# A change to a kernel

A Trainium2 kernel in raw Bass. Each change is traced through the code before it is run; then its result is given, and at the end why.

## The inputs

From the reference program:

~~~python
kernel_name = 'mk_xattn_ffn_d4_seqx_r4_1aedd6'
~~~

The reference program's inputs, by name, type and shape:

~~~text
x: float32 [4, 512, 256]
ctx_512: float32 [4, 512, 128]
L0_xattn_Wk: float32 [256, 256]
L0_xattn_bk: float32 [256]
L0_xattn_Wq: float32 [256, 256]
L0_xattn_bq: float32 [256]
L0_xattn_Wv: float32 [256, 256]
L0_xattn_bv: float32 [256]
L0_xattn_Wck: float32 [128, 256]
L0_xattn_bck: float32 [256]
L0_xattn_Wcq: float32 [256, 256]
L0_xattn_bcq: float32 [256]
L0_xattn_Wcv: float32 [128, 256]
L0_xattn_bcv: float32 [256]
L0_xattn_Wp: float32 [256, 256]
L0_xattn_bp: float32 [256]
L0_ffn_W1: float32 [1024, 256]
L0_ffn_b1: float32 [1024]
L0_ffn_W2: float32 [256, 1024]
L0_ffn_b2: float32 [256]
L1_xattn_Wq: float32 [256, 256]
L1_xattn_bq: float32 [256]
L1_xattn_Wk: float32 [128, 256]
L1_xattn_bk: float32 [256]
L1_xattn_Wv: float32 [128, 256]
L1_xattn_bv: float32 [256]
L1_xattn_Wo: float32 [256, 256]
L1_xattn_bo: float32 [256]
L1_ffn_W1: float32 [1024, 256]
L1_ffn_b1: float32 [1024]
L1_ffn_W2: float32 [256, 1024]
L1_ffn_b2: float32 [256]
L1_ffn_scale: float32 []
L2_xattn_ln1_g: float32 [256]
L2_xattn_ln1_b: float32 [256]
L2_xattn_ln2_g: float32 [256]
L2_xattn_ln2_b: float32 [256]
L2_xattn_a1_wq: float32 [16, 256, 32]
L2_xattn_a1_wk: float32 [16, 256, 32]
L2_xattn_a1_wv: float32 [16, 256, 32]
L2_xattn_a1_li1_w: float32 [512, 256]
L2_xattn_a1_li1_b: float32 [256]
L2_xattn_a1_lnx_g: float32 [256]
L2_xattn_a1_lnx_b: float32 [256]
L2_xattn_a1_lny_g: float32 [256]
L2_xattn_a1_lny_b: float32 [256]
L2_xattn_a1_ln3_g: float32 [256]
L2_xattn_a1_ln3_b: float32 [256]
L2_xattn_a1_li2_w: float32 [256, 1024]
L2_xattn_a1_li2_b: float32 [1024]
L2_xattn_a1_li3_w: float32 [1024, 256]
L2_xattn_a1_li3_b: float32 [256]
L2_xattn_a2_wq: float32 [16, 256, 32]
L2_xattn_a2_wk: float32 [16, 128, 32]
L2_xattn_a2_wv: float32 [16, 128, 32]
L2_xattn_a2_li1_w: float32 [512, 256]
L2_xattn_a2_li1_b: float32 [256]
L2_xattn_a2_lnx_g: float32 [256]
L2_xattn_a2_lnx_b: float32 [256]
L2_xattn_a2_lny_g: float32 [128]
L2_xattn_a2_lny_b: float32 [128]
L2_xattn_a2_ln3_g: float32 [256]
L2_xattn_a2_ln3_b: float32 [256]
L2_xattn_a2_li2_w: float32 [256, 1024]
L2_xattn_a2_li2_b: float32 [1024]
L2_xattn_a2_li3_w: float32 [1024, 256]
L2_xattn_a2_li3_b: float32 [256]
L2_ffn_w1_w: float32 [1024, 256]
L2_ffn_w1_s: float32 [1024]
L2_ffn_w2_w: float32 [1024, 256]
L2_ffn_w2_s: float32 [1024]
L2_ffn_h1_w: float32 [1024, 1024]
L2_ffn_h1_s: float32 [1024]
L2_ffn_h2_w: float32 [1024, 1024]
L2_ffn_h2_s: float32 [1024]
L2_ffn_w3_w: float32 [256, 1024]
L2_ffn_w3_s: float32 [256]
L3_xattn_Wq: float32 [256, 256]
L3_xattn_Wkv: float32 [512, 128]
L3_xattn_Wo: float32 [256, 256]
L3_ffn_gate_w: float32 [1024, 256]
L3_ffn_up_w: float32 [1024, 256]
L3_ffn_down_w: float32 [256, 1024]
L3_ffn_s_in: float32 [1]
L3_ffn_s_in_down: float32 [1]
~~~

## The kernel

This version passes the check below. Parts that the changes do not touch are left out, as marked.

~~~python
from collections import namedtuple
from contextlib import ExitStack
import numpy as np
import concourse.bass as bass
from concourse import mybir
P = 128
B, S, C, CC = 4, 512, 256, 128
HEADS = 16
NT = B * S // P
TB = S // P
KC = C // P
FF = 4 * C
KF = FF // P
# ... lines 14 to 26 left out
        self.sem, self.step, self.value = ctx.enter_context(nc.semaphore(name)), step, 0
    def due(self):
        self.value += self.step
        return Event(self, self.value)
class Lane:
    def __init__(self, engine, own=None):
        self.engine, self.own, self.seen = engine, own, {}
        self.latest, self.odd = None, 0
    def wait_ge(self, *events):
        for event in events:
            if event is not None and self.seen.get(event.by, 0) < event.value:
                self.seen[event.by] = event.value
                self.engine.wait_ge(event.by.sem, event.value)
class Banks:
    def __init__(self, aps):
        self.aps, self.free, self.n = aps, [None] * len(aps), 0
    def take(self):
        i = self.n % len(self.aps)
        self.n += 1
        return i, self.aps[i]
# ... lines 47 to 63 left out
Smax = namedtuple("Smax", "at un s qt tile after mm mx_after done")
Scores = namedtuple("Scores", "smax logits")
MaxRows = namedtuple("MaxRows", "at un after done")
TurnRows = namedtuple("TurnRows", "at un bank after mm")
RowsOut = namedtuple("RowsOut", "at un bank dst after copied spill landing spill_read")
ReadMaxRows = namedtuple("ReadMaxRows", "at un spill after landing")
Logits = namedtuple("Logits", "at un s kt tile after mm pb exp_after exp i_d diag_free diag")
# ... lines 71 to 76 stand in the diff
ProjectOut = namedtuple("ProjectOut", "ot n t bank after mm weight")
Residual = namedtuple("Residual", "bank dst src after done")
Hidden = namedtuple("Hidden", "bank weight src ks m after mm func out bias act_after done")
Output = namedtuple("Output", "bank h weight t at after mm dst add_after done")
Hidden3 = namedtuple("Hidden3", "bank terms after mm t t_free bias gelu copier high low high_after split")
Output3 = namedtuple("Output3", "bank terms after mm dst at add_after done")
Ternary = namedtuple("Ternary", "i w T th scratch after abs_done bank bank_free mm done")
SplitWeight = namedtuple("SplitWeight", "src high low after copied done")
# ... lines 85 to 102 left out
        self.n, self.b, self.j, self.job, self.u, self.last = n, b, j, job, u, last
        self.buf, self.stacked, self.smax, self.m_in, self.raw_out = None, [], None, None, []
class Stage:
    pass
def build_program(nc, dram, out):
    ctx = ExitStack()
    with ctx:
        def sb(scope, name, shape, dt=F32):
            return scope.enter_context(nc.sbuf_tensor(name, shape, dt))
        signals = {}
        def due(name):
            if name not in signals:
                signals[name] = Signal(nc, ctx, name)
            return signals[name].due()
        def sem(event):
            return event.by.sem
# ... lines 119 to 121 left out
        def landing(queue="sync", n=1):
            slot = slots[queue][n_dma[queue] % len(slots[queue])]
            n_dma[queue] += 1
            before = Event(slot, slot.value) if slot.value else None
            slot.value += slot.step * n
            return Landing(before, Event(slot, slot.value))
        plan = []
        add = plan.append
# ... lines 130 to 132 left out
        def load(dst, src, after=()):
# ... lines 134 to 139 left out
        bank_o = ctx.enter_context(nc.psum_tensor("bank_o", [P, 512], F32))
# ... lines 141 to 154 left out
        ones = sb(ctx, "ones", [P, P])
# ... lines 156 to 173 left out
        def add_rows(dst, row, after, op=ALU.add):
# ... lines 175 to 180 left out
        def turn(tiles, after, evac, dst, dst_low=None, affine=None, temp=None, evac_after=(), ring=None):
# ... lines 182 to 200 left out
        def norm_transposed(tile_of, ready, evac, width=C, gate=None, batches=range(B)):
# ... lines 202 to 204 left out
            for b in batches:
# ... lines 206 to 209 left out
                mine = []
# ... lines 211 to 217 left out
        class LazyNorm:
# ... lines 219 to 223 left out
            def steps(self, b, ring, more=()):
                state = {}
                def normal():
                    state["n"] = normalise([(xn[:, 0, i, :], X[:, TB * b + i, :], TB * b + i) for i in range(TB)],
                                           [self.e_stats[b], xn_free[0]])
                    if self.bias is not None:
                        row, e_row = self.bias
# ... lines 231 to 237 left out
        def make_stacks(tag, scope, D):
# ... lines 239 to 252 left out
            st.part, st.q_of, st.slots, st.K = P // 2, 2, st.H // 2, 3 * D
            st.QS = [sb(scope, f"{tag}_QS{i}", [P, st.slots, S], F32R) for i in range(st.n)]
            st.KS = [sb(scope, f"{tag}_KS{i}", [P, st.slots, S], F32R) for i in range(st.n)]
            st.ready = [due("stack_ones_pool" if i else "stack_ones_vector") for i in range(st.n)]
            st.v_ones = due("value_ones_made")
            add(StackInit(st, st.ready, st.v_ones))
            return st
        def attention(tag, scope, D, jobs, project, st, norm=None):
# ... lines 261 to 285 stand in the diff
                at.R = st.q_of * 2 * st.slots
                at.mT = sb(scope, f"{tag}_mT", [at.R, S], F32R)
            def scratch(name, shape, n):
                return [nc.dram_tensor(f"{tag}_spill_{name}{i}", shape, F32, kind="Internal").ap() for i in range(n)]
# ... lines 290 to 298 stand in the diff
            misc.free = [ALL.free[7]]
            units = []
            for b in range(B):
                for j, job in enumerate(jobs):
                    for u in range(NU):
                        un = Unit(len(units), b, j, job, u, j == len(jobs) - 1 and u == NU - 1)
                        un.buf = un.n % st.n
                        un.n_parts = 2 if D == 16 else 4
                        units.append(un)
            V_free, v_ready, n_v = [None, None], {}, [0]
            OT_free, OT_ready = [None], [None] * NU
# ... lines 310 to 318 stand in the diff
                if n:
                    delayed.append((tick[0] + n, step))
                else:
                    step()
            def run_due(gapped=True, chore=True):
                due_now = [d for d in delayed if d[0] <= tick[0]]
                for d in due_now:
                    delayed.remove(d)
                    d[1]()
                if chores and chore and (not gapped or tick[0] - last_chore[0] >= gap):
                    last_chore[0] = tick[0]
                    chores.pop(0)()
                tick[0] += 1
# ... lines 332 to 360 left out
            def read_stack(un, which, written):
# ... lines 362 to 364 left out
                at_ = landing(n=3 * st.q_of)
# ... lines 366 to 389 left out
            def smax(un, s, qt):
                m = un.n % 2
                i_t, tile = tiles.take()
# ... lines 393 to 404 left out
            def turn_max_rows(un, e):
                i_bank, bank = misc.take()
                mm, copied = due("rows_turned"), due("rows_copied")
# ... lines 408 to 420 left out
            def read_max_rows(un, written):
                in_l = landing(n=st.q_of)
                add(ReadMaxRows(at, un, max_dram[un.n % 3], [written, stack_done.get(un.n - st.n)], in_l))
                un.m_in = max_in[un.n] = in_l.done
            def key_tiles(mode):
                return [3, 2, 1, 0] if mode == "upper" else [0, 1, 2, 3]
            def probabilities(un, s, kt, fed):
                assert un.m_in is not None, (tag, un.n, tick[0], len(chores), delayed)
# ... lines 429 to 442 stand in the diff
                    if step in together:
                        add(Scores(step, logits))
                    else:
                        add(Scores(step, None))
                    add(step)
                if not together:
                    add(Scores(None, logits))
# ... lines 450 to 455 stand in the diff
                mm = due("attended")
                first, last = place == 0, place == TB - 1
# ... lines 458 to 464 stand in the diff
                values_left[un.b * len(jobs) + un.j] -= 1
                if last:
                    copy_group(un, g, mm)
# ... lines 468 to 474 stand in the diff
                un.raw_out.append(at_.done)
                if g == n_groups - 1:
                    later(1 + after_dma, lambda: sums_in(un))
            def sums_in(un):
                i, at_ = un.n % 2, landing("gpsimd")
                add(SumsIn(at, un, rec[i], den_dram[un.n % 3], [*un.raw_out, rec_free[i]], at_))
                den_read[un.n] = at_.done
                later(1 + after_dma, lambda: inverse(un, i, at_.done))
            def inverse(un, i, e):
                done, at_ = due("sums_inverted"), landing("gpsimd")
                add(Inverse(at, un, rec[i], [e], done, rec_dram[un.n % 3], rec_read.get(un.n - 3), at_))
                rec_free[i] = at_.done
                later(1 + after_dma, lambda: unit_in(un, at_.done))
            def unit_in(un, e):
                k = un.n % n_back
                at_ = landing("gpsimd", n=2)
                add(UnitIn(at, un, back[k], raw_dram[un.n % 3], rec_dram[un.n % 3], [e, *un.raw_out, back_free[k]], at_))
                raw_read[un.n] = rec_read[un.n] = at_.done
                later(2 + after_dma, lambda: divide(un, k, at_.done))
            def divide(un, k, e):
# ... lines 495 to 504 stand in the diff
                for _ in range(most):
                    if n_max[0] < min(upto, len(flat)):
                        un = flat[n_max[0]][0]
                        if len(un.stacked) == un.n_parts:
                            fed.append(smax(*flat[n_max[0]]))
# ... lines 510 to 534 left out
            for un in units:
                new = value_steps(units[un.n + 2]) if un.n + 2 < len(units) else []
                after = prepare(units[un.n + st.n]) if un.n + st.n < len(units) else []
                if D == 16:
                    new, after = new + after, []
                prep_at = at_tick + max(0, unit_ticks - 2 - gap * len(new))
                for g in range(n_groups):
                    for place, kt in enumerate(key_tiles(un.job["mode"])):
                        parts = []
# ... lines 544 to 554 stand in the diff
                finished.add(un.n)
                chores += after
            while pending:
                pending.pop(0)()
            run_all()
        def project_into(dst, Wo, src=None):
# ... lines 561 to 618 left out
        def three_passes(stationary, moving, ks, parts=ALL_TERMS):
            return [(stationary(a, k), moving(b, k)) for k in range(ks) for a, b in parts]
        def split_ffn(scope, tag, src, dst, bias, W1, b1, W2, make_w, affine=None, exact=False):
# ... lines 622 to 638 left out
            def turned(b, e_n):
                events = []
                for k in range(KC):
                    tiles = [xn[:, b % 2, i, k * P:(k + 1) * P] for i in range(TB)]
# ... lines 643 to 700 left out
        def L0_ffn(scope):
# ... lines 702 to 704 left out
            scratch = sb(scope, "L0f_scratch", [P, 2, KC * FF])
# ... lines 706 to 737 left out
        def L1_ffn(scope):
            W1, W2 = sb(scope, "L1f_W1", [P, KC, FF]), sb(scope, "L1f_W2", [P, KF, C])
            b1, b2 = sb(scope, "L1f_b1", [P, KF]), sb(scope, "L1f_b2", [P, C])
            scale = sb(scope, "L1f_scale", [P, 1])
# ... lines 742 to 821 left out
        def L2_attention(scope, a, Y):
# ... lines 823 to 846 left out
            if a == "a1":
                xt = norm_x(Y, both, ready=Y_ready)
                kt = xt
            else:
                with ExitStack() as inner:
                    tok = sb(inner, "L2_ctx_tok", [P, NT, CC])
                    e_in = load(tok[:, :, :], dram["ctx_512"].rearrange("b (t p) c -> p (b t) c", p=P))
                    kt = norm_transposed(lambda t: tok[:, t, :], lambda t: e_in, to_k, width=CC)
# ... lines 855 to 858 left out
            def project(b, *more):
                later = more[-1]
# ... lines 861 to 895 left out
        def L2_ffn(scope):
            parts = ("high", "low")
            act = [{w: sb(scope, f"L2g_act{i}_{w}", [P, 2, KF, S], F32R) for w in parts} for i in range(2)]
            xs = {w: act[1][w][:, :, 0:KC, :] for w in parts}
            raw = [sb(scope, f"L2g_raw{i}", [P, KF, P]) for i in range(2)]
# ... lines 901 to 908 left out
            e_load, e_split, raw_free, block_free = {}, {}, [None, None], [None, None]
# ... lines 910 to 935 left out
            def layer(src, ks, e_src, dst, e_free, scale, what):
                for m in range(KF):
# ... lines 938 to 948 left out
                    for b2, (i_bank, bank, e_g) in enumerate(banks):
# ... lines 950 to 960 left out
                        copied, done = due("hidden_acted"), due("hidden_halves")
# ... lines 962 to 1024 left out
        def L3_ffn(scope):
# ... lines 1026 to 1059 left out
            def transposed(s, qo, pieces, dst, after, copy_after=()):
                for i in range(0, len(pieces), 4):
                    part = pieces[i:i + 4]
# ... lines 1063 to 1164 left out
        def tensor_program(pe):
# ... lines 1166 to 1170 left out
            for s in plan:
# ... lines 1172 to 1180 left out
                elif kind is ProjectStack:
                    src, ks, _ = s.un.job[s.which + "src"](s.un.b)
# ... lines 1183 to 1186 left out
                elif kind is ProjectValues:
                    src, ks, _ = s.un.job["ksrc"](s.un.b)
# ... lines 1189 to 1195 left out
                elif kind is Scores and (s.smax or s.logits).at.D == 32:
# ... lines 1197 to 1200 left out
                    for i, (q, k) in enumerate((("high", "high"), ("high", "low"), ("low", "high"))):
                        if m is not None:
                            Q, K = m.at.st.Q[m.un.buf][q], m.at.st.K[m.un.buf][k]
# ... lines 1204 to 1209 left out
                        if l is not None:
                            Q, K = l.at.st.Q[l.un.buf][q], l.at.st.K[l.un.buf][k]
# ... lines 1212 to 1220 left out
                elif kind is Scores:
                    if s.smax is not None:
                        m = s.smax
                        st, causal = m.at.st, m.un.job["mode"] == "causal"
# ... lines 1225 to 1235 left out
                    if s.logits is not None:
                        x = s.logits
                        st, causal = x.at.st, x.un.job["mode"] == "causal"
# ... lines 1239 to 1258 left out
                elif kind is Values:
                    mode, st = s.un.job["mode"], s.at.st
                    V, k0 = st.V[s.i_v], P * s.kt
                    pe.wait_ge(*s.after)
                    if mode == "upper":
                        cuts = [(0, k0, False), (k0, k0 + P, True)] if s.kt else [(k0, k0 + P, True)]
                    else:
                        cuts = [(k0 if mode == "causal" else 0, S, False)]
                    heads = [(p, c) for p in range(len(s.parts)) for c in range(2)]
# ... lines 1268 to 1282 stand in the diff
                    for i in range(2):
                        at = slice((s.t + i) * P, (s.t + i + 1) * P)
                        mm = accumulate(s.bank[:, i * C:(i + 1) * C],
                                        [(s.ot[:, u, at], s.weight[:, u, :]) for u in range(s.n)])
                    mm.then_inc(sem(s.mm), 1)
# ... lines 1288 to 1326 left out
        def vector_program(dve):
            e, step = dve.engine, own["vector"]
            for s in plan:
# ... lines 1330 to 1333 left out
                elif kind is Stats:
# ... lines 1335 to 1346 left out
                    e.reciprocal(w, y).then_inc(step.sem, 1)
                    dve.wait_ge(step.due())
                    e.tensor_tensor(y, w, w, ALU.mult).then_inc(step.sem, 1)
                    dve.wait_ge(step.due())
                    e.tensor_tensor(y, y, v, ALU.mult).then_inc(step.sem, 1)
                    dve.wait_ge(step.due())
                    e.tensor_scalar(y, y, -0.5, 1.5, ALU.mult, ALU.add).then_inc(step.sem, 1)
                    dve.wait_ge(step.due())
                    e.tensor_tensor(rstd[:, s.t0:s.t1], w, y, ALU.mult).then_inc(sem(s.done), 1)
# ... lines 1356 to 1387 left out
                elif kind is ValuesOut and s.un.job["bv"] is not None:
                    D = s.at.D
# ... lines 1390 to 1401 left out
                elif kind is MaxRows:
# ... lines 1403 to 1405 left out
                        high, low = rows[:, :, :, 0], rows[:, :, :, 1]
                    else:
                        mx, mneg = s.at.mx[s.un.n % 2][:, :, :, :], s.at.mneg[s.un.n % 2]
                        high, low = mneg[:, :, :, 0, :], mneg[:, :, :, 1, :]
                    dve.wait_ge(*s.after)
# ... lines 1411 to 1416 stand in the diff
                elif kind is Residual:
                    dve.wait_ge(*s.after)
                    e.tensor_tensor(s.dst, s.src, s.bank.rearrange("p (t c) -> p t c", c=C), ALU.add).then_inc(sem(s.done), 1)
                elif kind is Ternary:
                    th, i = s.th, s.i
                    s0, s1 = s.scratch[:, 0, :], s.scratch[:, 1, :]
# ... lines 1423 to 1429 left out
                    e.tensor_scalar(th[:, i, 3:4], th[:, i, 0:1], -0.5, None, ALU.mult).then_inc(step.sem, 1)
# ... lines 1431 to 1446 left out
                elif kind is SplitWeight:
                    dve.wait_ge(s.copied)
                    e.tensor_tensor(s.low, s.src, s.high.bitcast(F32), ALU.subtract).then_inc(sem(s.done), 1)
                elif kind is Adapt:
                    dve.wait_ge(*s.after)
                    e.tensor_scalar(s.odd[:, :, :], s.odd_cols, s.scale[:, 0:1], None,
                                    ALU.mult).then_inc(signals["odd_ready"].sem, 1)
# ... lines 1454 to 1462 left out
                    for m in range(1, KF, 2):
# ... lines 1464 to 1467 left out
                        e.tensor_tensor(tm.rearrange("p (i q) -> p i q", i=4), ev, od, ALU.mult).then_inc(step.sem, 1)
# ... lines 1469 to 1475 left out
                elif kind is SplitBlock:
                    dve.wait_ge(*s.after)
                    if s.row is not None:
                        flat = s.raw.rearrange("p k n -> p (k n)")
                        dve.wait_ge(*s.row_after)
                        e.tensor_tensor(flat, flat, s.row, ALU.mult).then_inc(signals["rows_scaled"].sem, 1)
                    dve.wait_ge(s.copied)
                    e.tensor_tensor(s.low, s.raw, s.high.bitcast(F32), ALU.subtract).then_inc(sem(s.done), 1)
                elif kind is HiddenTile:
                    if s.up is not None:
                        dve.wait_ge(s.acted, *s.up_after)
                        e.scalar_tensor_tensor(out=s.h, in0=s.up, scalar=s.up_scale, in1=s.h, op0=ALU.mult,
                                               op1=ALU.mult).then_inc(sem(s.gated), 1)
                    dve.wait_ge(s.copied)
# ... lines 1490 to 1493 left out
                elif kind is WeightScale:
# ... lines 1495 to 1497 left out
                    e.reciprocal(g, c).then_inc(step.sem, 1)
                    dve.wait_ge(step.due())
                    e.tensor_scalar(g, g, FP8_MAX * FP4_MAX, None, ALU.mult).then_inc(step.sem, 1)
                    dve.wait_ge(step.due())
                    e.tensor_tensor(c, g, s.col[:, s.s_in:s.s_in + 1], ALU.mult).then_inc(step.sem, 1)
                    dve.wait_ge(step.due())
                    e.reciprocal(al, c).then_inc(sem(s.done), 1)
                elif kind is Quantise:
                    nb = s.n // BLOCK
                    am, sc8, M, inv, e8 = (q4.small[s.s][:, i, 0:nb] for i in range(5))
# ... lines 1508 to 1511 left out
                    e.tensor_scalar(am, am, 1.0 / FP4_MAX, s.gs, ALU.mult, ALU.mult).then_inc(step.sem, 1)
# ... lines 1513 to 1518 left out
                    e.tensor_scalar(M, e8, 2.0 ** -6, RNE / 8, ALU.max, ALU.mult).then_inc(step.sem, 1)
# ... lines 1520 to 1524 left out
                    e.tensor_scalar(inv, sc8, 2.0 ** -10, None, ALU.max).then_inc(step.sem, 1)
                    dve.wait_ge(step.due())
                    e.reciprocal(inv, inv).then_inc(step.sem, 1)
                    dve.wait_ge(step.due())
                    e.tensor_scalar(inv, inv, s.gs, 1.0 + 2.0 ** -22, ALU.mult, ALU.mult).then_inc(sem(s.inv), 1)
                elif kind is RoundFp4:
# ... lines 1531 to 1537 left out
                    e.tensor_scalar(mm, mm, 1.0, RNE / 2, ALU.max, ALU.mult).then_inc(step.sem, 1)
# ... lines 1539 to 1542 left out
                elif kind is GateUp:
                    dve.wait_ge(s.mm_u, s.silu)
                    e.scalar_tensor_tensor(out=s.hid, in0=s.bank_u, scalar=s.alpha_u, in1=s.hid, op0=ALU.mult,
                                           op1=ALU.mult).then_inc(sem(s.done), 1)
# ... lines 1547 to 1552 left out
        def scalar_program(act):
            e = act.engine
            for s in plan:
# ... lines 1556 to 1562 left out
                elif kind is Turn and s.evac not in ("vector", "affine_vector", "both_vector"):
                    act.wait_ge(s.mm, *s.evac_after)
                    if s.evac == "scalar":
                        e.activation(s.dst, s.bank, ACT.Copy).then_inc(sem(s.done), 1)
                    elif s.evac == "split":
                        e.activation(s.dst, s.bank, ACT.Copy).then_inc(sem(s.mid), 1)
# ... lines 1569 to 1584 left out
                elif kind is ValuesOut and s.un.job["bv"] is None:
                    D = s.at.D
                    act.wait_ge(*s.after)
                    e.activation(s.at.st.V[s.i_v][:, s.t0:s.t0 + s.n, :, 0:D],
                                 s.bank[:, 0:s.n * HEADS * D].rearrange("p (t h d) -> p t h d", t=s.n, d=D),
                                 ACT.Copy).then_inc(sem(s.done), 1)
                elif kind is RowsOut:
                    act.wait_ge(*s.after)
                    e.activation(s.dst, s.bank, ACT.Copy).then_inc(sem(s.copied), 1)
                elif kind is Logits:
                    q0 = P * s.kt if s.un.job["mode"] == "causal" else 0
# ... lines 1596 to 1601 stand in the diff
                elif kind is Ternary:
                    act.wait_ge(*s.after)
                    e.activation(s.scratch[:, 0, :], s.w, ACT.Abs,
                                 accum_out=s.th[:, s.i, 0:1]).then_inc(sem(s.abs_done), 1)
                elif kind is Hidden3:
                    act.wait_ge(*s.t_free)
                    e.activation(s.t, s.bank, ACT.Gelu, bias=s.bias).then_inc(sem(s.gelu), 1)
                    if s.copier == "scalar":
                        act.wait_ge(s.gelu, *s.high_after)
                        e.activation(s.high, s.t, ACT.Copy).then_inc(sem(s.gelu), 1)
                elif kind is SplitWeight:
                    act.wait_ge(*s.after)
                    e.activation(s.high, s.src, ACT.Copy).then_inc(sem(s.copied), 1)
                elif kind is Keep:
                    act.wait_ge(*s.after)
                    e.activation(s.dst, s.src, ACT.Copy).then_inc(sem(s.done), 1)
                elif kind is PickEven:
                    act.wait_ge(*s.copy_after)
                    e.activation(s.dst, s.bank, ACT.Copy).then_inc(sem(s.done), 1)
# ... lines 1621 to 1623 left out
                elif kind is SplitBlock:
# ... lines 1625 to 1629 left out
                    e.activation(s.high, s.raw, ACT.Copy).then_inc(sem(s.copied), 1)
                elif kind is HiddenTile:
                    act.wait_ge(*s.after)
                    e.activation(s.h, s.bank, s.func, scale=s.scale).then_inc(sem(s.acted), 1)
                    act.wait_ge(s.acted, s.gated, *s.copy_after)
                    e.activation(s.high, s.h, ACT.Copy).then_inc(sem(s.copied), 1)
                elif kind is Turn16:
                    n = len(s.pieces) * P
                    act.wait_ge(s.mm, *s.copy_after)
                    e.activation(s.dst, s.bank[:, 0:n].rearrange("p (j n) -> p j n", n=P),
                                 ACT.Copy).then_inc(sem(s.done), 1)
                elif kind is GateUp:
                    act.wait_ge(s.mm_g, *s.hid_after)
                    e.activation(s.hid, s.bank_g, ACT.Silu, scale=s.alpha_g).then_inc(sem(s.silu), 1)
        def gpsimd_program(pool):
            e, step = pool.engine, own["gpsimd"]
            for s in plan:
# ... lines 1647 to 1668 left out
                elif kind is AddRows:
                    pool.wait_ge(pool.latest, *s.after)
# ... lines 1671 to 1673 left out
                elif kind is AddTiles:
                    pool.wait_ge(pool.latest, *s.after)
                    e.tensor_tensor(s.dst, s.dst, s.src, ALU.add).then_inc(sem(s.done), 1)
                    pool.latest = s.done
                elif kind is RowsInit:
                    pool.wait_ge(pool.latest)
# ... lines 1680 to 1683 left out
                elif kind is StackInit:
                    st = s.st
                    pool.wait_ge(pool.latest)
                    for i in range(1, st.n):
                        for r in range(st.part - 32, P, st.part):
                            pool.wait_ge(pool.latest)
# ... lines 1690 to 1695 left out
                    if s.v_ones is not None:
                        pool.wait_ge(pool.latest)
# ... lines 1698 to 1700 left out
                elif kind is Logits and s.diag is not None:
                    pool.wait_ge(pool.latest, s.exp, s.diag_free)
                    e.tensor_tensor(s.at.diag[s.i_d][:, :, :], s.at.Pr[s.pb][:, :, P * s.kt:P * s.kt + P],
                                    after_q[:, :].unsqueeze(1).to_broadcast([P, 2, P]), ALU.mult).then_inc(sem(s.diag), 1)
                    pool.latest = s.diag
                elif kind is StackHalves:
                    pool.wait_ge(pool.latest, s.e_full, s.hi, *s.after)
# ... lines 1708 to 1714 stand in the diff
                    e.dma_start(s.raw_dram[s.g], s.raw).then_inc(sem(s.landing.done), 16)
                    e.dma_start(s.den_dram[heads * s.g:heads * s.g + heads],
                                s.raw[D:P:2 * D, :]).then_inc(sem(s.landing.done), 16)
                elif kind is SumsIn:
                    pool.wait_ge(s.landing.before, *s.after)
                    e.dma_start(s.rec[:, :], s.den_dram.rearrange("h (i f) -> (h i) f", f=s.at.st.H * S // P)).then_inc(
                        sem(s.landing.done), 16)
                elif kind is Inverse:
                    pool.wait_ge(s.landing.before, s.done, s.out_after)
                    e.dma_start(s.rec_dram.rearrange("h (i f) -> (h i) f", f=s.at.st.H * S // P), s.rec[:, :]).then_inc(
                        sem(s.landing.done), 16)
                elif kind is UnitIn:
                    D, H = s.at.D, s.at.st.H
                    pool.wait_ge(s.landing.before, *s.after)
                    e.dma_start(s.back[:, 0, :], s.raw_dram.rearrange("g (j r) n -> (g j) r n", r=2 * D)[:, 0:D, :]).then_inc(
                        sem(s.landing.done), 16)
                    e.dma_start(s.back[:, 1, :], s.rec_dram.unsqueeze(1).to_broadcast([H, D, S])).then_inc(
                        sem(s.landing.done), 16)
                elif kind is Divide:
                    pool.wait_ge(pool.latest, *s.after)
                    if s.first:
                        e.tensor_tensor(s.ot, s.back[:, 0, :], s.back[:, 1, :], ALU.mult).then_inc(sem(s.done), 1)
                    else:
                        e.tensor_tensor(s.back[:, 0, :], s.back[:, 0, :], s.back[:, 1, :],
                                        ALU.mult).then_inc(step.sem, 1)
                        pool.wait_ge(step.due())
                        e.tensor_tensor(s.ot, s.ot, s.back[:, 0, :], ALU.add).then_inc(sem(s.done), 1)
                    pool.latest = s.done
                elif kind is PickInit:
                    pool.wait_ge(pool.latest)
# ... lines 1745 to 1750 left out
                elif kind is Adapt:
                    pool.odd += 1
                    pool.wait_ge(pool.latest, Event(signals["odd_ready"], pool.odd), *s.after)
                    for m in range(0, KF, 2):
# ... lines 1755 to 1758 left out
                        e.tensor_tensor(tm.rearrange("p (i q) -> p i q", i=4), ev, od, ALU.mult).then_inc(step.sem, 1)
# ... lines 1760 to 1766 left out
                elif kind is WeightScale:
                    c, g = s.col[:, 3 * s.i:3 * s.i + 1], s.col[:, 3 * s.i + 1:3 * s.i + 2]
                    pool.wait_ge(pool.latest, s.maxed)
                    e.partition_all_reduce(c, g, P, RED.max).then_inc(sem(s.reduced), 1)
                    pool.latest = s.reduced
                elif kind is Quantise:
                    nb = s.n // BLOCK
                    blocks = lambda a: a.rearrange("p (n k) -> p n k", k=BLOCK)
                    pool.wait_ge(pool.latest, s.inv)
                    e.tensor_tensor(blocks(q4.y[s.s][:, 0:s.n]), blocks(s.src),
                                    q4.small[s.s][:, 3, 0:nb].unsqueeze(2).to_broadcast([P, nb, BLOCK]),
                                    ALU.mult).then_inc(sem(s.scaled), 1)
                    pool.latest = s.scaled
                elif kind is RoundFp4:
                    nb = s.n // BLOCK
                    blocks = lambda a: a.rearrange("p (n k) -> p n k", k=BLOCK)
                    pool.wait_ge(pool.latest, s.rounded, s.q_free)
                    e.tensor_tensor(blocks(q4.qq[s.s][:, 0:s.n]), blocks(q4.y[s.s][:, 0:s.n]),
                                    q4.small[s.s][:, 1, 0:nb].unsqueeze(2).to_broadcast([P, nb, BLOCK]),
                                    ALU.mult).then_inc(sem(s.done), 1)
                    pool.latest = s.done
        def sync_program(sp):
            e = sp.engine
            for s in plan:
# ... lines 1791 to 1801 left out
                elif kind is ReadStack:
# ... lines 1803 to 1805 left out
                    for r, part in enumerate((0, 0, 1) if s.which == "q" else (0, 1, 0)):
                        halves = s.spill[part].rearrange("(s q d) n -> q d s n", q=st.q_of, d=D)
                        for q in range(st.q_of):
                            row = st.part * q + D * r
                            e.dma_start(stack[row:row + D, :, :].bitcast(F32), halves[q]).then_inc(sem(s.landing.done), 16)
                elif kind is RowsOut and s.landing is not None:
                    sp.wait_ge(s.landing.before, s.copied, s.spill_read)
                    e.dma_start(s.spill, s.dst.bitcast(F32)).then_inc(sem(s.landing.done), 16)
                elif kind is ReadMaxRows:
# ... lines 1815 to 1817 left out
                    for q in range(st.q_of):
                        row = st.part * q + st.K
# ... lines 1820 to 1865 left out
~~~

## The check

Each version is built for the chip and then run in the instruction-level simulator with its race detector on. The run must end, and the outputs must be finite and agree with the reference within bounds. A version can fail by a data race, a semaphore race, a deadlock, NaN or inf, wrong values, a read of memory that it has not written, or a refusal by the build. The simulator fills memory that was never written with NaN and refuses most reads of bytes that still belong to an earlier tile. The race detector takes semaphore waits and drains, with what follows from them, as order. Queue order serves between TensorE's matmuls and transposes, except in the row-tile case below; on another engine it does not order a compute instruction's write after an earlier compute instruction's read, whatever the distance. It also counts as data races, when nothing orders them, two engines on one PSUM bank and 32-partition quadrant, reads included; two matmuls from different row tiles of one tiling mode into one bank and quadrant; and two Pool instructions in which different Q7 cores both read or both write the same 16 partitions, the cores being counted from each operand's start partition. A wait on an engine's compute instruction covers its earlier compute instructions. Most reads of SBUF or PSUM bytes last written under another tensor's name are refused, padding included.

## Change 1, to the kernel above

~~~diff
--- before.py
+++ after.py
@@ -71,6 +71,11 @@
 Values = namedtuple("Values", "at un g kt first last parts i_v after mm")
 CopyGroup = namedtuple("CopyGroup", "at un g raw after done raw_dram den_dram out_after landing")
 SumsIn = namedtuple("SumsIn", "at un rec den_dram after landing")
+SumTiles = namedtuple("SumTiles", "engine dst a b after done")
+SumKeys = namedtuple("SumKeys", "sums bank after mm")
+SumsOut = namedtuple("SumsOut", "dst bank after done")
+InvertPart = namedtuple("InvertPart", "part after done")
+Scale = namedtuple("Scale", "ot raw inverse after done")
 Inverse = namedtuple("Inverse", "at un rec after done rec_dram out_after landing")
 UnitIn = namedtuple("UnitIn", "at un back raw_dram rec_dram after landing")
 Divide = namedtuple("Divide", "at un back ot first after done")
@@ -261,25 +266,30 @@
             H, NU = st.H, HEADS // st.H
             at = Stage()
             at.st, at.D, at.scale = st, D, float(1.0 / np.sqrt(D))
-            at.GP = 2 if D == 16 else 1
+            at.GP = 2
             n_pairs, n_groups = H // 2, H // 2 // at.GP
             unit_ticks = n_pairs * TB
-            lead = unit_ticks + (6 if D == 16 else 4)
-            lag, gap, after_mm, after_dma = (1, 2, 1, 2) if D == 16 else (2, 1, 0, 1)
+            lead = unit_ticks + (6 if D == 16 else 5)
+            lag, gap, after_mm, after_dma = (1, 2, 1, 2) if D == 16 else (1, 1, 0, 1)
             upper = jobs[0]["mode"] == "upper"
+            any_tick = D == 32 or jobs[0]["mode"] == "causal"
             if D == 16:
                 at.hi = [sb(scope, f"{tag}_hi{i}", [P, S], F32R) for i in range(2)]
                 at.lo = [sb(scope, f"{tag}_lo{i}", [P, S], F32R) for i in range(2)]
             at.full = ([sb(scope, f"{tag}_full{i}", [P, S])[:, :] for i in range(2)] if D == 16 else
                        [xn[:, 0, 2 * i:2 * i + 2, :].rearrange("p t c -> p (t c)") for i in range(2)])
-            NP_ = 6
+            NP_ = 6 if D == 16 or upper else 7
             at.Pr = [sb(scope, f"{tag}_P{i}", [P, 2, S]) for i in range(NP_)]
             OT = sb(scope, f"{tag}_OT", [P, NU, S]) if D == 16 else ctxT
             raw = [xn[:, 1, 2 * i:2 * i + 2, :].rearrange("p t c -> p (t c)") for i in range(2)]
-            n_back = 2 if D == 16 else 1
-            back = [sb(scope, f"{tag}_back{i}", [P, 2, S]) for i in range(n_back)]
-            rec = [sb(scope, f"{tag}_rec{i}", [P, H * S // P]) for i in range(2)]
-            at.diag = [sb(scope, f"{tag}_diag{i}", [P, 2, P]) for i in range(4)] if upper else None
+            n_back = 2
+            if D == 16:
+                back = [sb(scope, f"{tag}_back{i}", [P, 2, S]) for i in range(n_back)]
+                rec = [sb(scope, f"{tag}_rec{i}", [P, H * S // P]) for i in range(2)]
+            else:
+                sums = [sb(scope, f"{tag}_sums{i}", [P, 2, S]) for i in range(4)]
+                inv = [sb(scope, f"{tag}_inv{i}", [P, S]) for i in range(2)]
+            at.diag = [sb(scope, f"{tag}_diag{i}", [P, 2, P]) for i in range(6)] if upper else None
             at.mx = [sb(scope, f"{tag}_mx{i}", [P, TB, st.q_of, st.slots]) for i in range(2)]
             if D == 16:
                 at.mneg = [sb(scope, f"{tag}_mneg{i}", [P, TB, st.q_of, 2, st.slots], F32R) for i in range(2)]
@@ -290,9 +300,9 @@
             if D == 16:
                 max_dram = scratch("max_rows", [at.R, S], 3)
                 split_dram = {w: scratch(f"{w}_halves", [2, P, S], 3) for w in "qk"}
-            raw_dram = scratch("raw", [n_groups, P, S], 3)
-            den_dram = scratch("den", [H, S], 3)
-            rec_dram = scratch("rec", [H, S], 3)
+                raw_dram = scratch("raw", [n_groups, P, S], 3)
+                den_dram = scratch("den", [H, S], 3)
+                rec_dram = scratch("rec", [H, S], 3)
             tiles = Banks([bank_t[i] for i in range(3)])
             tiles.free = [[ALL.free[2 * i], ALL.free[2 * i + 1]] for i in range(3)]
             o_free, misc = [ALL.free[6]], Banks([bank_m[:, :]])
@@ -310,9 +320,10 @@
             hi_free, n_split = [None, None], [0]
             stack_done, spill_read, max_read, max_in = {}, {}, {}, {}
             finished, values_left = set(), [NU * n_groups * TB] * (B * len(jobs))
-            mx_free, P_free, diag_free, raw_free = [None, None], [None] * NP_, [None] * 4, [None, None]
+            mx_free, P_free, diag_free, raw_free = [None, None], [[] for _ in range(NP_)], [None] * 6, [None, None]
             back_free, rec_free = [None] * n_back, [None, None]
             raw_read, den_read, rec_read = {}, {}, {}
+            sums_free, inv_free, summed, n_sums = [None] * 4, [None, None], {}, [0]
             n_pair, n_group, n_diag = [0], [0], [0]
             tick, delayed, chores, maxima, last_chore = [0], [], [], [], [-9]
             def later(n, step):
@@ -429,14 +440,15 @@
                 i_t, tile = tiles.take()
                 pb = n_pair[0] % NP_
                 n_pair[0] += 1
+                p_free, P_free[pb] = P_free[pb], []
                 mm, e_p = due("logits"), due("probabilities")
                 stack_done[un.n] = mm
                 e_m, i_d = None, None
                 if upper:
-                    i_d = n_diag[0] % 4
+                    i_d = n_diag[0] % 6
                     n_diag[0] += 1
                     e_m = due("diagonal_masked")
-                logits = Logits(at, un, s, kt, tile, [*tiles.free[i_t], un.m_in], mm, pb, [mm, P_free[pb]], e_p, i_d,
+                logits = Logits(at, un, s, kt, tile, [*tiles.free[i_t], un.m_in], mm, pb, [mm, *p_free], e_p, i_d,
                                 diag_free[i_d] if upper else None, e_m)
                 together = [x for x in fed[-1:] if D == 32 and x.s != s]
                 for step in fed:
@@ -450,6 +462,46 @@
                 add(logits)
                 tiles.free[i_t] = [e_p]
                 return pb, e_p, i_d, e_m
+            def add_up(un, s, place, part):
+                if place == 0:
+                    i = n_sums[0] % 4
+                    n_sums[0] += 1
+                    summed[un.n, s] = [i, None, part]
+                    return
+                i, e, first = summed[un.n, s]
+                engine = "gpsimd" if place == 1 + s or (place == 3 and not upper) else "vector"
+                done = due("summed_" + engine)
+                other = at.Pr[first[0]] if place == 1 else sums[i]
+                add(SumTiles(engine, sums[i], other, at.Pr[part[0]],
+                             [part[1], first[1], sums_free[i]] if place == 1 else [part[1], e], done))
+                summed[un.n, s][1] = done
+                for pb in (part[0], first[0])[:2 if place == 1 else 1]:
+                    P_free[pb] = P_free[pb] + [done]
+                if place == TB - 1 and s == n_pairs - 1:
+                    chores.insert(0, lambda: sum_keys(un))
+            def sum_keys(un):
+                i_bank, bank = misc.take()
+                mm, copied = due("keys_summed"), due("sums_out")
+                i = un.n % 2
+                mine = [summed.pop((un.n, s)) for s in range(n_pairs)]
+                add(SumKeys([sums[m[0]] for m in mine], bank, [misc.free[i_bank], *[m[1] for m in mine]], mm))
+                for m in mine:
+                    sums_free[m[0]] = mm
+                out = SumsOut(inv[i][:, :], bank, [mm, inv_free[i]], copied)
+                later(1, lambda: add(out))
+                misc.free[i_bank] = copied
+                for k in range(TB):
+                    later(2 + k, lambda k=k: invert_part(un, i, k, copied))
+            def invert_part(un, i, k, e):
+                done = due("sums_inverted")
+                add(InvertPart(inv[i][:, k * P:(k + 1) * P], [e], done))
+                if k == TB - 1:
+                    later(1, lambda: scale(un, i, done))
+            def scale(un, i, e):
+                done = due("divided")
+                add(Scale(OT[:, un.u, :], un.raw, inv[i][:, :], [e, un.raw_done, OT_free[0]], done))
+                raw_free[un.i_raw] = inv_free[i] = OT_ready[un.u] = done
+                last_unit(un)
             def values(un, g, kt, place, parts):
                 i_v, e_v, n_v_tiles = v_ready[un.b, un.j]
                 assert n_v_tiles == TB, (tag, un.n, g, kt, tick[0], len(chores))
@@ -458,7 +510,7 @@
                 add(Values(at, un, g, kt, first, last, parts, i_v, [e_v, *[p[1] for p in parts], *[p[3] for p in parts],
                                                                     o_free[0] if first else None], mm))
                 for pb, _, i_d, _ in parts:
-                    P_free[pb] = mm
+                    P_free[pb] = P_free[pb] + [mm]
                     if upper:
                         diag_free[i_d] = mm
                 V_free[i_v] = mm
@@ -468,7 +520,12 @@
             def copy_group(un, g, e_o):
                 r = n_group[0] % 2
                 n_group[0] += 1
-                done, at_ = due("group_copied"), landing("gpsimd", n=2)
+                done = due("group_copied")
+                if D == 32:
+                    add(CopyGroup(at, un, g, raw[r], [e_o, raw_free[r]], done, None, None, None, None))
+                    o_free[0], un.i_raw, un.raw, un.raw_done = done, r, raw[r], done
+                    return
+                at_ = landing("gpsimd", n=2)
                 add(CopyGroup(at, un, g, raw[r], [e_o, raw_free[r]], done, raw_dram[un.n % 3], den_dram[un.n % 3],
                               [raw_read.get(un.n - 3), den_read.get(un.n - 3)], at_))
                 o_free[0], raw_free[r] = done, at_.done
@@ -495,10 +552,15 @@
                 done = due("divided")
                 add(Divide(at, un, back[k], OT[:, un.u, :], un.j == 0, [e, OT_free[0], OT_ready[un.u]], done))
                 back_free[k] = OT_ready[un.u] = done
+                last_unit(un)
+            def last_unit(un):
                 if un.last:
                     steps = project(un.b, OT, NU, list(OT_ready), misc, OT_free, later)
                     later(2, lambda: chores.extend(steps))
-            flat = [(un, s, qt) for un in units for s in range(n_pairs) for qt in range(TB)]
+            if D == 16:
+                flat = [(un, s, qt) for un in units for s in range(n_pairs) for qt in range(TB)]
+            else:
+                flat = [(un, s, qt) for un in units for qt in range(TB) for s in range(n_pairs)]
             n_max = [0]
             def feed(upto, most=2):
                 fed = []
@@ -544,11 +606,13 @@
                         for p in range(at.GP):
                             fed = feed(at_tick + lead + 1)
                             parts.append(probabilities(un, g * at.GP + p, kt, fed))
+                            if D == 32:
+                                later(2, lambda un=un, p=p, place=place, part=parts[-1]: add_up(un, p, place, part))
                             if len(pending) > lag:
                                 pending.pop(0)()
                             if at_tick == prep_at:
                                 chores += new
-                            run_due(chore=p == at.GP - 1)
+                            run_due(chore=any_tick or p == at.GP - 1)
                             at_tick += 1
                         pending.append(lambda un=un, g=g, kt=kt, place=place, parts=parts: values(
                             un, g, kt, place, parts))
@@ -1268,15 +1332,20 @@
                     for i, (q0, q1, masked) in enumerate(cuts):
                         for p, c in heads:
                             pb, _, i_d, _ = s.parts[p]
-                            row = 2 * st.D * (2 * p + c)
+                            row = 32 * (2 * p + c)
                             head = s.un.u * st.H + 2 * (s.g * s.at.GP + p) + c
                             moving = s.at.diag[i_d][:, c, :] if masked else s.at.Pr[pb][:, c, q0:q1]
                             mm = e.matmul(bank_o[row:row + 32, q0:q1], V[:, s.kt, head, :], moving,
                                           start=s.first and i == 0, stop=s.last and i == len(cuts) - 1,
                                           tile_position=(0, row))
-                            if st.D == 32 and i == 0:
-                                mm = e.matmul(bank_o[row + 32:row + 64, :], ones[:, 0:32], s.at.Pr[pb][:, c, :],
-                                              start=s.first, stop=s.last, tile_position=(0, row + 32))
+                    mm.then_inc(sem(s.mm), 1)
+                elif kind is SumKeys:
+                    pe.wait_ge(*s.after)
+                    for p in range(2):
+                        for c in range(2):
+                            row = 32 * (2 * p + c)
+                            mm = e.matmul(s.bank[row:row + 32, :], ones[:, 0:32], s.sums[p][:, c, :], start=True, stop=True,
+                                          tile_position=(0, row))
                     mm.then_inc(sem(s.mm), 1)
                 elif kind is ProjectOut:
                     pe.wait_ge(*s.after)
@@ -1411,6 +1480,12 @@
                     e.tensor_copy(high, mx).then_inc(step.sem, 1)
                     dve.wait_ge(step.due())
                     e.tensor_tensor(low, mx, high.bitcast(F32), ALU.subtract).then_inc(sem(s.done), 1)
+                elif kind is SumTiles and s.engine == "vector":
+                    dve.wait_ge(*s.after)
+                    e.tensor_tensor(s.dst[:, :, :], s.a[:, :, :], s.b[:, :, :], ALU.add).then_inc(sem(s.done), 1)
+                elif kind is InvertPart:
+                    dve.wait_ge(*s.after)
+                    e.reciprocal(s.part, s.part).then_inc(sem(s.done), 1)
                 elif kind is Inverse:
                     dve.wait_ge(*s.after)
                     e.reciprocal(s.rec[:, :], s.rec[:, :]).then_inc(sem(s.done), 1)
@@ -1596,6 +1671,9 @@
                     act.wait_ge(*s.exp_after)
                     e.activation(s.at.Pr[s.pb][:, :, q0:S], s.tile[:, :, q0:S], ACT.Exp,
                                  scale=s.at.scale).then_inc(sem(s.exp), 1)
+                elif kind is SumsOut:
+                    act.wait_ge(*s.after)
+                    e.activation(s.dst, s.bank, ACT.Copy).then_inc(sem(s.done), 1)
                 elif kind is CopyGroup:
                     act.wait_ge(*s.after)
                     e.activation(s.raw, bank_o[:, :], ACT.Copy).then_inc(sem(s.done), 1)
@@ -1708,7 +1786,15 @@
                     e.tensor_tensor(s.low[:, :], s.full, s.high[:, :].bitcast(F32),
                                     ALU.subtract).then_inc(sem(s.lo), 1)
                     pool.latest = s.lo
-                elif kind is CopyGroup:
+                elif kind is SumTiles and s.engine == "gpsimd":
+                    pool.wait_ge(pool.latest, *s.after)
+                    e.tensor_tensor(s.dst[:, :, :], s.a[:, :, :], s.b[:, :, :], ALU.add).then_inc(sem(s.done), 1)
+                    pool.latest = s.done
+                elif kind is Scale:
+                    pool.wait_ge(pool.latest, *s.after)
+                    e.tensor_tensor(s.ot, s.raw, s.inverse, ALU.mult).then_inc(sem(s.done), 1)
+                    pool.latest = s.done
+                elif kind is CopyGroup and s.landing is not None:
                     D = s.at.D
                     heads = P // (2 * D)
                     pool.wait_ge(s.landing.before, s.done, *s.out_after)
~~~

### Trace

**1. The diff, hunk by hunk.**
- Namedtuples: five new kinds.
- Attention head: GP becomes 2 for D=32; lead 4→5 over `unit_ticks`; lag 2→1; NP_ becomes 7 for D=32 that is not upper. For D=32, `back`/`rec` give way to `sums` (4) and `inv` (2). `diag` goes 4→6.
- DRAM scratch: raw, den, rec become D=16 only.
- State: `P_free` becomes lists; `sums_free`, `inv_free`, `summed` are new.
- `probabilities`: takes and empties the slot's list; diag modulo 6.
- New `add_up`, `sum_keys`, `invert_part`, `scale`.
- `values`, `copy_group`, `divide`/`last_unit`, `flat` order, main loop.
- Engines: Values loses the ones matmul and uses 32-row outputs; SumKeys (PE), SumTiles (DVE/Pool), InvertPart (DVE), SumsOut (ACT), Scale (Pool).

**2. Shapes for D=32.** OT is `ctxT` with 128 rows per unit, so H=4, n_pairs=2, n_groups=1, NU=4, unit_ticks=8. `values_left` starts at NU·1·4=16 per job, and four calls per unit times four units give 16. The `range(2)` loops in SumKeys match n_pairs.

**3. Values output.** Rows are `32 * (2 * p + c)` = 0, 32, 64, 96, and head is `un.u*4 + 2*p + c`, so `raw` holds the four heads in order, 32 rows each: the order the old `(g j) r` readback gave. Does the start flag damage a neighbour? `start=s.first and i == 0`; each head has its own quadrant, and the Trainium skill's PSUM page says the clear covers one bank times the quadrants written. In upper, kt=3 comes first: columns 0:384 clear the bits, then 384:512 overwrite on clear bits. All 512 columns are written. For D=16, 2·D is 32, so nothing moves.

**4. What is summed.** The old ones matmul read `Pr[pb][:, c, :]` in full, unmasked, even in upper. SumTiles adds full tiles of the four key tiles, and SumKeys multiplies by `ones[:, 0:32]`, giving each head's sum on its 32 rows. Would causal leave columns below q0 stale? The removed matmul also read all 512 columns, and would have added stale columns to its denominator in a causal D=32 job, contradicting a passing result. The D=32 jobs are therefore those where exp starts at q0=0.

**5. Slots of Pr.** Pair k calls `later(2, ... add_up)`, which runs in tick k+2 after that tick's probabilities. A place 0 part is registered as read only at place 1, pair k+2, so at tick k+4. Values for pairs k, k+1 are appended after k+1; with lag 1 the pop comes at tick k+4, after its probabilities. The slot is reused at k+6 (six slots) or k+7. For odd pair k+1 the add comes at k+5, reuse at k+7 or later. Both events are therefore in `P_free` when `p_free, P_free[pb] = P_free[pb], []` takes it, and `[mm, *p_free]` waits for both. diag slots (6) get `diag_free = mm` at k+4 and are reused at k+6. The Pool read of Pr by the mask is covered, since Values waits `p[3]`.

**6. Sums slots.** Unit 0 takes 0, 1; unit 1 takes 2, 3; unit 2 takes 0, 1. Place 1 writes `sums[i]` after `part[1], first[1], sums_free[i]`; later places wait `[part[1], e]`, e being the preceding add. For s=0: Pool, DVE, then Pool (or DVE in upper); for s=1: DVE, Pool, Pool/DVE. Each in-place add waits for the previous one's event. Does unit 2 find `sums_free` set? Unit 0's last add is at tick 9, where `chores.insert(0, ...)` puts `sum_keys` at the front; that tick's chore call can run it. Unit 2's place 1 add runs at tick 20. Set in time.

**7. SumKeys and its bank.** `misc.free[i_bank]` and the last add of each pair are waited; `sums_free` becomes `mm`. Four fp32 matmuls at (0, row) all share row tile 0 with different column tiles, hence different quadrants of one bank: not the row-tile clash. `ones` and `sums` are both F32 in SBUF, N=512 fills one bank. SumsOut on ACT waits mm and `inv_free`; `misc.free = copied` guards the next writer.

**8. A deadlock through the delayed SumsOut?** `copied` is promised at tick T and `add(out)` lands at T+1, where `due_now` precedes the chore. A following chore using misc enters the plan after out. InvertPart comes at T+2..T+5, Scale at T+6. Every printed wait is on a step already in the plan when it is captured.

**9. inv and raw.** `[mm, inv_free[i]]` for unit n+2 is read about 16 ticks after unit n's, and Scale of n ran 6 ticks after its own sum. `un.raw_done` is set in `copy_group`: unit 0's last Values pop at tick 10, Scale near tick 15. For the final unit `pending` is emptied before `run_all()`. `raw_free[r]` is read at unit n+2's copy, tick 26 for unit 0's slot, well after 15. Scale waits the last InvertPart, which covers its three earlier ones, and `raw_done`.

**10. Scale drops the add for `un.j` > 0.** Divide had `s.first`; Scale always writes. That would lose a first job's result if a D=32 call had two jobs. The job lists lie in lines left out, so nothing is concluded. `OT_free[0]` is still waited; earlier writes to OT by Pool are ordered through `pool.latest`. Where project sets `OT_free` is left out; Scale steps are 8 ticks apart, as the Divides were, but each unit now carries one extra chore.

**11. Smax order and lead.** flat now has qt outside and s inside, so s = index mod 2. The index fed is at_tick + 13, opposite parity to the current pair, so `x.s != s` still pairs Scores from different pairs. First and last entries of a unit are still (0,0) and (1,3). Unit n+1's last maximum is fed at 8n+2, where the old lead of 12 gave 8n+3: one tick more margin before `assert un.m_in is not None`.

**12. Operands.** Pool instructions touch SBUF only, all from partition 0, so cores keep their own partitions; DVE adds start both inputs in one quadrant; reciprocal is in place on SBUF. CopyGroup gets its ten fields with None landing, and the Pool branch requires `s.landing is not None`. The removed DRAM names are reached only by D=16 paths. Semaphore names `sums_inverted` and `divided` stay on one engine each.

**13. Space and D=16.** D=32 grows by sums 16 KiB, inv 4 KiB, diag 2 KiB or one Pr 4 KiB, less back 4 KiB and a little rec: about 18 to 20 KiB per partition. The total cannot be formed from the printed lines. For D=16, only a call whose first job is causal changes, with chores allowed on either tick but still gap 2 apart.

**14. Weighing.** No printed line shows a fault. Unclosed are the space total, the job count for Scale and the chore timing behind `OT_free`. The riskiest new access is the second reader of Pr, on DVE or Pool, against the exp that reuses the slot; `[mm, *p_free]` closes it, since both events are recorded by k+5 and reuse begins at k+6. The forecast is a pass.

Verdict before the run: it passes the check (chance of passing: 77 in 100).

### Result

The version passed the check. It also gave the right result on a Trainium2 chip.

## Why change 1 passed

A near version failed with a data race:

~~~text
RaceCondition: Single-core race (core 0)
WRITE(L2a1_diag0) without proper synchronization with prior op READ(L2a1_diag0) which is PE instruction #4091, but this WRITE is only synchronized with PE instructions through #4086.
Prior Instruction I-7309 :  PE Matmult out=[dt.float32@bank_o_set+384:[[512, 32], [1, 128]]] in=[dt.float32@L2a1_diag0_set:[[256, 128], [1, 128]], dt.float32@L2a1_V0_set+1536:[[2048, 128], [1, 32]]] start_tensor_calc=False stop_tensor_calc=False tile_size=(128, 32) tile_position=(0, 0) 
[cut]
~~~

From that version to this one:

~~~diff
--- before.py
+++ after.py
@@ -279,5 +279,5 @@
             at.full = ([sb(scope, f"{tag}_full{i}", [P, S])[:, :] for i in range(2)] if D == 16 else
                        [xn[:, 0, 2 * i:2 * i + 2, :].rearrange("p t c -> p (t c)") for i in range(2)])
-            NP_ = 6
+            NP_ = 6 if D == 16 or upper else 7
             at.Pr = [sb(scope, f"{tag}_P{i}", [P, 2, S]) for i in range(NP_)]
             OT = sb(scope, f"{tag}_OT", [P, NU, S]) if D == 16 else ctxT
@@ -290,5 +290,5 @@
                 sums = [sb(scope, f"{tag}_sums{i}", [P, 2, S]) for i in range(4)]
                 inv = [sb(scope, f"{tag}_inv{i}", [P, S]) for i in range(2)]
-            at.diag = [sb(scope, f"{tag}_diag{i}", [P, 2, P]) for i in range(4)] if upper else None
+            at.diag = [sb(scope, f"{tag}_diag{i}", [P, 2, P]) for i in range(6)] if upper else None
             at.mx = [sb(scope, f"{tag}_mx{i}", [P, TB, st.q_of, st.slots]) for i in range(2)]
             if D == 16:
@@ -321,5 +321,5 @@
             stack_done, spill_read, max_read, max_in = {}, {}, {}, {}
             finished, values_left = set(), [NU * n_groups * TB] * (B * len(jobs))
-            mx_free, P_free, diag_free, raw_free = [None, None], [[] for _ in range(NP_)], [None] * 4, [None, None]
+            mx_free, P_free, diag_free, raw_free = [None, None], [[] for _ in range(NP_)], [None] * 6, [None, None]
             back_free, rec_free = [None] * n_back, [None, None]
             raw_read, den_read, rec_read = {}, {}, {}
@@ -446,5 +446,5 @@
                 e_m, i_d = None, None
                 if upper:
-                    i_d = n_diag[0] % 4
+                    i_d = n_diag[0] % 6
                     n_diag[0] += 1
                     e_m = due("diagonal_masked")
~~~

The place most easily broken is reuse of the `diag` slots. With `at.GP = 2` and lag 1, `values` for pairs 0 and 1 is popped in tick 4, after that tick's `probabilities` has captured `diag_free[i_d]` for pair 4. Only then does `diag_free[i_d] = mm` record the reader.

With `n_diag[0] % 4`, pair 4 takes slot 0 before pair 0's reader is recorded, so the Pool mask's wait on `s.diag_free` misses it. With `n_diag[0] % 6` the next user of slot 0 is pair 6, captured in tick 6, two ticks after the event exists.

The near version's message fits: a WRITE of `L2a1_diag0` is ordered only through PE #4086, while the READ is #4091. The reader's output starts at column 384 and its flag is False, which is the masked cut of kt 3, the first place in upper. The writer is likely the Pool multiply for pair 4; the message does not name it.

Before the change, GP 1 with lag 2 popped pair 0 in tick 3, so four slots were enough. The deciding rule, a write needs a wait that covers another engine's earlier read, comes from the stated check and the message. The message says nothing about the seventh `Pr` slot.

The trace in hindsight. The forecast was right. Step 5 decided it: diag slots have "`diag_free = mm` at k+4 and are reused at k+6", which is the exact margin the near version lacked. Step 14 named the `Pr` readers as riskiest instead; the near run failed on `diag`. Both margins recount correctly.



Step 4 rested on inference from the passing kernel, and steps 10 and 13 left the job count, the `OT_free` timing and the space total to left-out lines. The passing build and run settle these for this version: it fits, no D=32 result lost a job, and no race on OT was reported. The chip result was right as well.

To carry over. When a change groups pairs or alters the lag before a consumer is issued, recount for each ring the tick in which the free event is recorded against the tick in which the slot's next writer captures it.
